# A change to a kernel

A Trainium2 kernel in raw Bass. Each change is traced through the code before it is run; then its result is given, and at the end why.

## The inputs

From the reference program:

~~~python
kernel_name = 'mk_macaron_d1_jaxref_r4_074989'
_drawn_inputs = setup_inputs
def setup_inputs(seed: int=0):
    np.random.seed(seed)
    _w = jnp.asarray
    def _L0_attn_setup():
        import jax, jax.numpy as jnp
        import numpy as np
        B, S, D, H = (4, 512, 256, 16)
        DH = D // H
        key = jax.random.key(seed)
        ks = jax.random.split(key, 9)
        sc = 0.02
        return {'x': jax.random.normal(ks[0], (B, S, D), jnp.float32), 'WQ': jax.random.normal(ks[1], (D, D), jnp.float32) * sc, 'bQ': jax.random.normal(ks[2], (D,), jnp.float32) * sc, 'WK': jax.random.normal(ks[3], (D, D), jnp.float32) * sc, 'bK': jax.random.normal(ks[4], (D,), jnp.float32) * sc, 'WV': jax.random.normal(ks[5], (D, D), jnp.float32) * sc, 'bV': jax.random.normal(ks[6], (D,), jnp.float32) * sc, 'WO': jax.random.normal(ks[7], (DH, D), jnp.float32) * sc, 'bO': jax.random.normal(ks[8], (D,), jnp.float32) * sc}
    _L0_attn_in = _L0_attn_setup()
    def _L0_ffn_setup():
        import jax, jax.numpy as jnp
        import numpy as np
        N_EXPERTS = 16
        TOP_K = 4
        HIDDEN = 256
        INTER = 128
        B, S = (2, 256)
        key = jax.random.key(seed)
        k1, k2, k3, k4, k5 = jax.random.split(key, 5)
        return {'hidden_states': jax.random.normal(k1, (B, S, HIDDEN), dtype=jnp.float32), 'gate_w': jax.random.normal(k2, (N_EXPERTS, HIDDEN), dtype=jnp.float32) * 0.02, 'w1': jax.random.normal(k3, (N_EXPERTS, HIDDEN, INTER), dtype=jnp.float32) * 0.02, 'w3': jax.random.normal(k4, (N_EXPERTS, HIDDEN, INTER), dtype=jnp.float32) * 0.02, 'w2': jax.random.normal(k5, (N_EXPERTS, INTER, HIDDEN), dtype=jnp.float32) * 0.02}
    _L0_ffn_in = _L0_ffn_setup()
    _d = {'L0_attn_x': _L0_attn_in['x'], 'L0_attn_WQ': _L0_attn_in['WQ'], 'L0_attn_bQ': _L0_attn_in['bQ'], 'L0_attn_WK': _L0_attn_in['WK'], 'L0_attn_bK': _L0_attn_in['bK'], 'L0_attn_WV': _L0_attn_in['WV'], 'L0_attn_bV': _L0_attn_in['bV'], 'L0_attn_WO': _L0_attn_in['WO'], 'L0_attn_bO': _L0_attn_in['bO'], 'L0_ffn_gate_w': _L0_ffn_in['gate_w'], 'L0_ffn_w1': _L0_ffn_in['w1'], 'L0_ffn_w3': _L0_ffn_in['w3'], 'L0_ffn_w2': _L0_ffn_in['w2']}
    _x0 = _d['L0_attn_x']
    _d['L0_attn_x'] = jax.random.normal(jax.random.fold_in(jax.random.key(seed), 1), (4, 1024, 256), dtype=_x0.dtype)
    del _x0
    return _d
def setup_inputs(seed=0):
    import zlib
    import numpy as np
    out = dict(_drawn_inputs(seed))
    spreads = {}
    factors = {'L0_attn_WQ': 8.0,
     'L0_attn_bQ': 8.0,
     'L0_attn_WK': 8.0,
     'L0_attn_bK': 8.0,
     'L0_attn_WV': 6.879,
     'L0_attn_bV': 8.0,
     'L0_attn_WO': 5.379,
     'L0_ffn_gate_w': 8.0,
     'L0_ffn_w1': 8.0,
     'L0_ffn_w3': 8.0,
     'L0_ffn_w2': 8.0}
    for name, (base, spread) in spreads.items():
        noise = np.random.default_rng([zlib.crc32(name.encode()), seed]).standard_normal(out[name].shape)
        drawn = base * np.exp(spread * noise) if base else spread * noise
        out[name] = jnp.asarray(drawn.astype(out[name].dtype))
    for name, factor in factors.items():
        out[name] = (out[name] * factor).astype(out[name].dtype)
    return out
~~~

## The kernel

This version passes the check below. Parts that the changes do not touch are left out, as marked.

~~~python
from contextlib import ExitStack
import concourse.bass as bass
from concourse import mybir
F32 = mybir.dt.float32
F32R = mybir.dt.float32r
BF16 = mybir.dt.bfloat16
ALU = mybir.AluOpType
ACT = mybir.ActivationFunctionType
AX = mybir.AxisListType
P = 128
B, S, D = 4, 1024, 256
TOKENS = B * S
# ... lines 13 to 15 left out
CHUNK = CHUNK_TILES * P
CHUNKS = TOKENS // CHUNK
# ... lines 18 to 21 left out
H, DH = 16, 16
QUAD = 4
QUADS = H // QUAD
QT = S // P
HALF = 512
# ... lines 27 to 29 left out
Q_PART = [0, 0, 1, 0, 2, 1]
K_PART = [0, 1, 0, 2, 0, 1]
SROWS = DH * len(Q_PART)
MROWS = 2
class Steps:
    def __init__(self, eng, sem):
        self.eng, self.sem, self.n, self.base = eng, sem, 0, 0
    def then(self, ins, alone=False):
# ... lines 38 to 40 left out
        if alone:
            self.eng.sem_inc(self.sem, 1)
            self.n += 1
class Norm:
    def __init__(self, nc, ctx, name):
        def sb(n, shape, dt):
            return ctx.enter_context(nc.sbuf_tensor(f"{name}_{n}", shape, dt))
        def sem(n):
            return ctx.enter_context(nc.semaphore(f"{name}_{n}"))
# ... lines 50 to 60 left out
        self.turned = ctx.enter_context(nc.psum_tensor(f"{name}_turned", [P, 2, HALF], F32))
# ... lines 62 to 68 left out
    def vector_stats(self, dve, steps, x_res, c, tiles):
        for j in tiles:
            ins = dve.bn_stats(self.stats[:, j, :], x_res[:, bass.ds(c * CHUNK_TILES + j, 1), :])
# ... lines 72 to 91 left out
    def vector_apply(self, dve, x_res, c, tiles):
        for j in tiles:
            dve.tensor_scalar(self.xn[:, j, :].rearrange("p (a d) -> p a d", a=1),
                              x_res[:, bass.ds(c * CHUNK_TILES + j, 1), :],
# ... lines 96 to 103 left out
    def scalar_start(self, act):
        act.sem_inc(self.xt_ready, 2)
    def scalar_copy(self, act, j, k):
        act.wait_ge(self.turned_ready, k * CHUNK_TILES + j + 1)
        act.activation(self.xt[:, :, j * P:(j + 1) * P],
                       self.turned[:, j % 2, 0:KT * P].rearrange("p (h t) -> p h t", h=KT),
                       ACT.Copy).then_inc(self.xt_ready, 1)
    def scalar_hi(self, act, k, par):
        act.wait_ge(self.xt_ready, (k + 1) * CHUNK_TILES + 2)
        act.activation(self.xt_hi[:, bass.ds(par, 1), :, :], self.xt[:, :, :].rearrange("p (a h) t -> p a h t", a=1),
                       ACT.Copy).then_inc(self.hi_ready, 1)
    def vector_lo(self, dve, k, par):
        dve.wait_ge(self.hi_ready, k + 1)
        dve.tensor_tensor(self.xt_lo[:, bass.ds(par, 1), :, :], self.xt[:, :, :].rearrange("p (a h) t -> p a h t", a=1),
                          self.xt_hi[:, bass.ds(par, 1), :, :].bitcast(F32), ALU.subtract).then_inc(self.lo_ready, 1)
def three_passes(pe, out, a_hi, a_lo, b_hi, b_lo, first, last):
    pe.matmul(out, a_hi, b_hi, start=first, stop=False)
    pe.matmul(out, a_lo, b_hi, start=False, stop=False)
    return pe.matmul(out, a_hi, b_lo, start=False, stop=last)
def ffn(nc, name, x_in, x_res, ident, gate_w, w1, w3, w2, out):
    with ExitStack() as ctx:
        def sb(n, shape, dt):
            return ctx.enter_context(nc.sbuf_tensor(f"{name}_{n}", shape, dt))
        def ps(n, shape):
            return ctx.enter_context(nc.psum_tensor(f"{name}_{n}", shape, F32))
        def sem(n):
            return ctx.enter_context(nc.semaphore(f"{name}_{n}"))
        norm = Norm(nc, ctx, f"{name}_norm")
# ... lines 132 to 155 left out
        o_ps = ps("o_ps", [P, 2, HALF])
        x_loaded = [sem(f"x_loaded{c}") for c in range(CHUNKS)] if x_in is not None else []
# ... lines 158 to 179 left out
        stored = sem("stored")
        block = ctx.enter_context(nc.Block())
        w_dmas = 2 * WGROUP + 1
        @block.sync
        def _(sp):
            def load_weights(g):
                if g >= 2:
                    sp.wait_ge(w_lo_ready, g - 1)
                n = KT * INTER
                for i, w in enumerate((w1, w3)):
                    for e in range(WGROUP):
                        sp.dma_start(w_stage[:, g % 2, e, i * n:(i + 1) * n].rearrange("p (k i) -> p k i", k=KT),
                                     w[g * WGROUP + e].rearrange("(k p) i -> p k i", p=P)).then_inc(w_loaded[g % 2], 16)
                es = slice(g * WGROUP, (g + 1) * WGROUP)
                sp.dma_start(w_stage[:, g % 2, :, 2 * n:], w2[es].rearrange("e p d -> p e d")).then_inc(w_loaded[g % 2], 16)
            sp.dma_start(gate_rows[:, :], gate_w).then_inc(gate_loaded, 16)
            if x_in is not None:
                x_view = x_in.rearrange("b (c j p) d -> (b c) p j d", p=P, j=CHUNK_TILES)
                sp.dma_start(x_res[:, 0:CHUNK_TILES, :], x_view[0]).then_inc(x_loaded[0], 16)
            load_weights(0)
            load_weights(1)
            if x_in is not None:
                for c in range(1, CHUNKS):
                    sp.dma_start(x_res[:, c * CHUNK_TILES:(c + 1) * CHUNK_TILES, :], x_view[c]).then_inc(x_loaded[c], 16)
            for g in range(2, E // WGROUP):
                load_weights(g)
            if out is not None:
                out_view = out.rearrange("b (c j p) d -> (b c) p j d", p=P, j=CHUNK_TILES)
                for c in range(CHUNKS):
                    sp.wait_ge(o_free[0], E * (c + 1) + 1)
                    sp.wait_ge(o_free[1], E * (c + 1) + 1)
                    sp.dma_start(out_view[c], x_res[:, c * CHUNK_TILES:(c + 1) * CHUNK_TILES, :]).then_inc(stored, 16)
                sp.wait_ge(stored, 16 * CHUNKS)
        @block.gpsimd
        def _(pool):
# ... lines 215 to 218 left out
            with pool.Fori(1, CHUNKS) as k:
# ... lines 220 to 224 left out
        def _(act):
            norm.scalar_start(act)
            act.sem_inc(g_free, 2)
            def prepare(k, par, e):
# ... lines 229 to 232 left out
                if e == 9:
                    act.wait_ge(logit_turned, k + 1)
                    act.activation(logit_t[:, :], norm.turned[:, 0, 0:P], ACT.Copy).then_inc(logit_copied, 1)
            def expert(n, par):
# ... lines 237 to 241 left out
                act.activation(act_hi[:, par, :], act_f[:, par, :], ACT.Copy).then_inc(act_hi_ready, 1)
            def cut_weights(g):
                act.wait_ge(w_loaded[g % 2], 16 * w_dmas * (g // 2 + 1))
                act.activation(w_hi[:, g * WGROUP:(g + 1) * WGROUP, :], w_stage[:, g % 2, :, :],
                               ACT.Copy).then_inc(w_hi_ready, 1)
# ... lines 247 to 252 left out
            def chunk(c, prep, first=False):
                for e in range(E):
                    expert(c * E + e, e % 2)
                    if first and e % WGROUP == 0 and e // WGROUP + 2 < E // WGROUP:
# ... lines 257 to 260 left out
            with act.Fori(1, CHUNKS - 1) as c:
                chunk(c, True)
            chunk(CHUNKS - 1, False)
        @block.vector
        def _(dve):
            steps = Steps(dve, steps_sem)
            dve.sem_inc(u_free, 2)
            dve.sem_inc(o_free[0], 1)
            dve.sem_inc(o_free[1], 1)
            dve.memset(ones[:, :], 1.0)
            steps.then(dve.memset(gate_t[:, :, :], 0.0))
            def router(k):
# ... lines 273 to 277 left out
                dve.sem_inc(logit_taken, 1)
# ... lines 279 to 295 left out
            def weigh_experts(par):
# ... lines 297 to 299 left out
                steps.then(dve.scalar_tensor_tensor(
                    score[:, bass.ds(par, 1), :, :].rearrange("p a j e -> p (a j) e"), expo[:, :, :], 0.5,
# ... lines 302 to 317 left out
            def add_half(n, c, par, e, half):
                dve.wait_ge(o_ready[half], n + 3)
                dve.wait_ge(o_free[half], n + 1)
                for j in (2 * half, 2 * half + 1):
                    xs = x_res[:, bass.ds(c * CHUNK_TILES + j, 1), :]
                    ins = dve.scalar_tensor_tensor(
                        xs, o_ps[:, half, (j % 2) * D:(j % 2 + 1) * D].rearrange("p (a d) -> p a d", a=1),
                        score[:, bass.ds(par, 1), j, e:e + 1].rearrange("p a b -> p (a b)"),
                        xs, ALU.mult, ALU.add)
                ins.then_inc(o_free[half], 1)
            def expert(n, par, before):
# ... lines 329 to 331 left out
                if before is not None:
# ... lines 333 to 337 left out
                if before is not None:
# ... lines 339 to 344 left out
            if x_in is not None:
# ... lines 346 to 357 left out
            def chunk(c, first, prep):
                at = steps.n
                for e in range(E):
# ... lines 361 to 363 left out
                    else:
                        before = None if first else (n - 1, c - 1, (c + 1) % 2, E - 1)
                    expert(n, e % 2, before)
                    if first and e % WGROUP == 0 and e // WGROUP + 2 < E // WGROUP:
                        cut_weights(e // WGROUP + 2)
                    if first and e == 0 and x_in is not None:
                        for i in range(1, CHUNKS):
# ... lines 371 to 375 left out
            with dve.Fori(1, CHUNKS - 1) as c:
# ... lines 377 to 380 left out
            chunk(CHUNKS - 1, False, False)
            n = CHUNKS * E
            for half in range(2):
                add_half(n - 1, CHUNKS - 1, (CHUNKS - 1) % 2, E - 1, half)
        @block.tensor
        def _(pe):
            pe.sem_inc(o_ready[0], 2)
            pe.sem_inc(o_ready[1], 2)
            pe.wait_ge(gate_loaded, 16)
            for h in range(KT):
                ins = pe.transpose(norm.turned[:, 0, h * E:(h + 1) * E], gate_rows[:, h * P:(h + 1) * P], ident[0:E, 0:E])
            ins.then_inc(gate_turned, 1)
            pe.wait_ge(gate_ready, 1)
            def prepare(k, e):
                if 3 <= e < 3 + CHUNK_TILES:
                    norm.tensor_turn(pe, ident, e - 3, k)
                if e == 8:
                    pe.wait_ge(norm.xt_ready, (k + 1) * CHUNK_TILES + 2)
                    for h in range(KT):
                        for j in range(CHUNK_TILES):
                            ins = pe.matmul(norm.turned[j * EPAD:(j + 1) * EPAD, 0, 0:P], gate_t[:, h, :],
                                            norm.xt[:, h, j * P:(j + 1) * P], start=(h == 0), stop=(h == KT - 1))
                    ins.then_inc(logit_turned, 1)
                if e == 10:
                    pe.wait_ge(logit_copied, k + 1)
                    pe.transpose(norm.turned[:, 1, 0:P], logit_t[:, :], ident[:, :]).then_inc(logit_ready, 1)
            def up(n, par, xpar, e, c):
                pe.wait_ge(w_hi_ready, e // WGROUP + 1)
                pe.wait_ge(w_lo_ready, e // WGROUP + 1)
                pe.wait_ge(norm.hi_ready, c + 1)
                pe.wait_ge(norm.lo_ready, c + 1)
                for i, (dst, free, ready) in enumerate(((g_ps, g_free, g_ready), (u_ps, u_free, u_ready))):
                    pe.wait_ge(free, n + 1)
                    for h in range(KT):
                        ws = slice((i * KT + h) * INTER, (i * KT + h + 1) * INTER)
                        xs = [t[:, bass.ds(xpar, 1), h, :].rearrange("p a t -> p (a t)") for t in (norm.xt_hi, norm.xt_lo)]
                        ins = three_passes(pe, dst[:, par, :], w_hi[:, e, ws], w_lo[:, e, ws],
                                           xs[0], xs[1], h == 0, h == KT - 1)
                    ins.then_inc(ready, 1)
            def down(n, par, e):
                pe.wait_ge(act_hi_ready, n + 1)
                pe.wait_ge(act_lo_ready, n + 1)
                for half in range(2):
                    pe.wait_ge(o_free[half], n + 1)
                    for j in (2 * half, 2 * half + 1):
                        ts = slice(j * P, (j + 1) * P)
                        ins = three_passes(pe, o_ps[:, half, (j % 2) * D:(j % 2 + 1) * D],
                                           act_hi[:, par, ts], act_lo[:, par, ts],
                                           w_hi[:, e, 2 * KT * INTER:], w_lo[:, e, 2 * KT * INTER:], True, True)
                    ins.then_inc(o_ready[half], 1)
            for e in range(E):
                prepare(0, e)
            def chunk(c, first, prep):
                for e in range(E):
                    n = c * E + e
                    up(n, e % 2, c % 2, e, c)
                    if e or not first:
                        down(n - 1, (e + 1) % 2, (e + E - 1) % E)
                    if prep:
                        prepare(c + 1, e)
            chunk(0, True, True)
            with pe.Fori(1, CHUNKS - 1) as c:
                chunk(c, False, True)
            chunk(CHUNKS - 1, False, False)
            down(CHUNKS * E - 1, (E - 1) % 2, E - 1)
class Rows:
    def __init__(self, nc, ctx, parts):
        self.nc, self.parts = nc, parts
# ... lines 449 to 461 stand in the diff
            return ctx.enter_context(nc.sbuf_tensor(f"proj_{n}", shape, dt))
        def sem(n):
            return ctx.enter_context(nc.semaphore(f"proj_{n}"))
        norm = Norm(nc, ctx, "proj_norm")
        w_stage = sb("w_stage", [P, 3, KT, D], F32)
        w_hi = sb("w_hi", [P, 3, KT, D], F32R)
        w_lo = sb("w_lo", [P, 3, KT, D], F32R)
        bias_cols = sb("bias_cols", [P, 2, KT], F32)
        bias_v = sb("bias_v", [P, 2, D], F32)
        whole = sb("whole", [P, 4, CHUNK], F32)
        rest = sb("rest", [P, 4, CHUNK], F32)
        cut = sb("cut", [P, 4, 3, CHUNK], BF16)
        qk_ps = ctx.enter_context(nc.psum_tensor("proj_qk_ps", [P, 4, HALF], F32))
        v_ps = ctx.enter_context(nc.psum_tensor("proj_v_ps", [P, 2, HALF], F32))
        loaded = sem("loaded")
        w_hi_ready = sem("w_hi_ready")
        w_lo_ready = sem("w_lo_ready")
        steps_sem = sem("steps")
        qk_ready = sem("qk_ready")
        whole_ready = sem("whole_ready")
        first_ready = sem("first_ready")
# ... lines 483 to 489 stand in the diff
        block = ctx.enter_context(nc.Block())
        @block.sync
        def _(sp):
            for i, w in enumerate(weights):
                sp.dma_start(w_stage[:, i, :, :], w.rearrange("(k p) n -> p k n", p=P)).then_inc(loaded, 16)
            with nc.allow_non_contiguous_dma(reason="two columns of biases"):
                for i in range(2):
# ... lines 497 to 504 stand in the diff
            first = S // CHUNK
            for c in range(first):
                store(c)
# ... lines 508 to 524 stand in the diff
                act.activation(cut[:, i, 1, :], rest[:, i, :], ACT.Copy).then_inc(second_ready, 1)
            def take(c, par, more):
                for i in range(4):
                    n = c * 4 + i
                    act.wait_ge(qk_ready, n + 1)
                    act.wait_ge(rest_ready, n + 1)
                    act.activation(whole[:, i, :], qk_ps[:, i, :], ACT.Identity,
                                   bias=bias_cols[:, i // 2, i % 2:i % 2 + 1]).then_inc(whole_ready, 1)
                    act.wait_ge(stored[i], 16 * (c + 1))
                    act.activation(cut[:, i, 0, :], qk_ps[:, i, :], ACT.Identity,
                                   bias=bias_cols[:, i // 2, i % 2:i % 2 + 1]).then_inc(first_ready, 1)
                    if more and i < 2:
                        norm.scalar_copy(act, 2 * i, c + 1)
                        norm.scalar_copy(act, 2 * i + 1, c + 1)
                    if more and i == 1:
                        norm.scalar_hi(act, c + 1, par)
                    if i:
                        second(c, i - 1)
                second(c, 3)
            act.wait_ge(loaded, 16 * loads)
            act.activation(w_hi[:, :, :, :], w_stage[:, :, :, :], ACT.Copy).then_inc(w_hi_ready, 1)
            for j in range(CHUNK_TILES):
                norm.scalar_copy(act, j, 0)
            norm.scalar_hi(act, 0, 0)
            with act.Fori(0, CHUNKS - 1) as c:
                take(c, (c + 1) % 2, True)
            take(CHUNKS - 1, None, False)
        @block.gpsimd
        def _(pool):
            norm.pool_start(pool)
            norm.pool_root(pool, 0)
            norm.pool_root(pool, 1)
            pool.sem_inc(rest_ready, 4)
            def take(c, norms):
                for i in range(4):
                    if norms and i == 2:
                        norm.pool_root(pool, c + 2)
                    n = c * 4 + i
                    pool.wait_ge(whole_ready, n + 1)
                    pool.wait_ge(first_ready, n + 5)
                    pool.wait_ge(third_ready, n + 1)
                    pool.tensor_tensor(rest[:, i, :], whole[:, i, :], cut[:, i, 0, :],
                                       ALU.subtract).then_inc(rest_ready, 1)
            with pool.Fori(0, CHUNKS - 2) as c:
                take(c, True)
            for c in (CHUNKS - 2, CHUNKS - 1):
                take(c, False)
        @block.vector
        def _(dve):
            steps = Steps(dve, steps_sem)
            dve.sem_inc(v_free, 2)
            dve.memset(v_res[:, :, :, DH:DH + 1], 1.0)
            def stats(k):
                norm.vector_stats(dve, steps, x_res, k, range(CHUNK_TILES))
            def apply(k):
                norm.vector_rstd(dve, steps, k)
                norm.vector_apply(dve, x_res, k, range(CHUNK_TILES))
            def third(c, i):
                dve.wait_ge(second_ready, c * 4 + i + 1)
                dve.tensor_tensor(cut[:, i, 2, :], rest[:, i, :], cut[:, i, 1, :],
                                  ALU.subtract).then_inc(third_ready, 1)
            def take_values(c, v):
                dve.wait_ge(v_ready, c * 2 + v + 1)
                dve.tensor_tensor(v_res[:, bass.ds(c * CHUNK_TILES + 2 * v, 2), :, 0:DH],
                                  v_ps[:, v, :].rearrange("p (j h d) -> p j h d", j=2, h=H),
                                  bias_v[:, :, :].rearrange("p j (h d) -> p j h d", h=H),
                                  ALU.add).then_inc(v_free, 1)
            dve.sem_inc(third_ready, 4)
# ... lines 593 to 616 left out
            with dve.Fori(0, CHUNKS - 2) as c:
# ... lines 618 to 620 left out
            chunk(CHUNKS - 2, (CHUNKS - 1) % 2, True, False)
            chunk(CHUNKS - 1, None, False, False)
        @block.tensor
        def _(pe):
            def project_chunk(c, more):
                pe.wait_ge(norm.hi_ready, c + 1)
                pe.wait_ge(norm.lo_ready, c + 1)
                xt = [[t[:, bass.ds(c % 2, 1), h, :].rearrange("p a t -> p (a t)") for t in (norm.xt_hi, norm.xt_lo)]
# ... lines 629 to 653 left out
            with pe.Fori(0, CHUNKS // 2 - 1) as pair:
# ... lines 655 to 657 left out
            for c in (CHUNKS - 2, CHUNKS - 1):
                project_chunk(c, c < CHUNKS - 1)
                values(c, c % 2)
def attention(nc, x_res, v_res, ident, ident_b, mask_qk, wo, bo, rows):
    with ExitStack() as ctx:
        def sb(n, shape, dt):
            return ctx.enter_context(nc.sbuf_tensor(f"attn_{n}", shape, dt))
        def ps(n, shape):
            return ctx.enter_context(nc.psum_tensor(f"attn_{n}", shape, F32))
        def sem(n):
            return ctx.enter_context(nc.semaphore(f"attn_{n}"))
        q_rows, k_rows, qk_loaded = rows.q, rows.k, rows.loaded
        v_now = sb("v_now", [P, QUADS, QT, QUAD * (DH + 1)], F32)
        PROB = [0, 1, 2, 0, 1, 2, 3, 4]
        prob = [sb(f"prob{i}", [P, QUAD, S - PROB.index(i) * P], F32) for i in range(max(PROB) + 1)]
        max_a = sb("max_a", [P, 2, QUAD, QT], F32)
        max_b = sb("max_b", [P, 2, QUAD, QT // 2], F32)
        neg_max = sb("neg_max", [QUAD * QT, P], F32)
        max_parts = sb("max_parts", [QUAD * QT, MROWS, P], BF16)
        o_sb = sb("o_sb", [P, S], F32)
        values = sb("values", [P, QT, QUAD, DH + 1], F32)
        inv = sb("inv", [P, QT, QUAD, 1], F32)
        weighted = sb("weighted", [P, QT, QUAD, DH], F32)
        pairs = sb("pairs", [P, QT, 2, DH], F32)
        z = sb("z", [P, QT, 32], F32)
        z_t = sb("z_t", [P, 2, P], F32)
        wo_block = sb("wo_block", [P, QT // 2, D], F32)
        a_ps = ps("a_ps", [P, 2, HALF])
        b_ps = ps("b_ps", [P, 2, S])
        o_ps = ps("o_ps", [P, S])
        wo_zeroed = sem("wo_zeroed")
        wo_loaded = sem("wo_loaded")
        ones_ready = sem("ones_ready")
        o_zeroed = sem("o_zeroed")
# ... lines 692 to 699 left out
        o_copied = sem("o_copied")
        inv_ready = sem("inv_ready")
        values_taken = sem("values_taken")
        max_ready = sem("max_ready")
        max_cut = sem("max_cut")
        max_loaded = sem("max_loaded")
        z_ready = sem("z_ready")
        z_turned = sem("z_turned")
        steps_sem = sem("steps")
        pool_steps_sem = sem("pool_steps")
        block = ctx.enter_context(nc.Block())
        slots = []
        for kt in range(QT):
            heads = 1 if kt < 4 else 2 if kt < 6 else 4
            slots += [(kt, h, heads) for h in range(0, QUAD, heads)]
        steps_n = len(slots)
        last_slot = [max(n for n, slot in enumerate(slots) if slot[0] == kt) for kt in range(QT)]
        banks = []
        for qt in reversed(range(QT)):
            keys = (qt + 1) * P
            for first in range(0, keys, HALF):
                width = min(HALF, keys - first)
                heads = HALF // width
                banks += [(qt, first, width, first + width == keys, h, heads) for h in range(0, QUAD, heads)]
        beside_n = [(n + 1) * len(banks) // steps_n - n * len(banks) // steps_n for n in range(steps_n)]
        AHEAD = 16
        early = sum(beside_n[AHEAD:])
        def beside(n):
            at = sum(beside_n[AHEAD:n]) if n >= AHEAD else early + sum(beside_n[:n])
            return banks[at:at + beside_n[n]], 2 if n >= AHEAD else 1
        QUARTER = HALF // 2
        def quarters(kt):
            qs = list(range(kt * P // QUARTER, S // QUARTER))
            return qs[1:] + qs[:1]
        WEIGH = [(6, 7, 8, 9), (10, 11, 12, 13), (14, 15, 16), (17, 18, 19), (20, 21), (22, 23), (24,), (25,)]
        LEAD = 12
        COPY_AT, TURN_AT, INVERT_AT, OUTPUT_AT = 3, 6, 7, 10
        lead_kts = sum(last < LEAD for last in last_slot)
        a_first = len(banks) + early + 1 + sum(beside_n[:LEAD])
        a_seq = QUADS * (len(banks) + 1) + 2 + QT // 2
        assert a_seq % 2 == 0
        b_unit = steps_n + 1
        assert b_unit * QUADS % 2 == 0
        def prob_at(kt, query):
            return query - PROB.index(PROB[kt]) * P
        class Ring:
            def __init__(self):
                self.base, self.n, self.odd = 0, 0, 0
            def take(self):
                bank, number = (self.odd + self.n) % 2, self.base + self.n
                self.n += 1
                return bank, number
            def sequence(self, b):
                self.base, self.n, self.odd = a_first + b * a_seq, 0, a_first % 2
        def b_place(b, q, n, first=False):
            at = q * b_unit + n - 1 + (n > TURN_AT) + (first and n <= TURN_AT)
            return at % 2, b * QUADS * b_unit + at
        def b_place_values(b, q, more):
            at = (q + 1) * b_unit + (TURN_AT if more else -1)
            return at % 2, b * QUADS * b_unit + at
        @block.sync
        def _(sp):
            def load_max(u, q):
                sp.wait_ge(max_cut, u + 1)
                for r in range(MROWS):
# ... lines 765 to 773 stand in the diff
                    if not last or q < QUADS - 1:
# ... lines 775 to 781 stand in the diff
        @block.gpsimd
        def _(pool):
# ... lines 784 to 789 stand in the diff
            pool.wait_ge(ones_ready, 1)
            def copy(b, q):
                pool.tensor_copy(v_now[:, q, :, :],
                                 v_res[:, bass.ds(b * QT, QT), q * QUAD:(q + 1) * QUAD, :]
                                 .rearrange("p t h d -> p t (h d)")).then_inc(v_copied, 1)
            def head_sum(b, q):
                pool.wait_ge(inv_ready, b * QUADS + q + 1)
                ins = pool.tensor_tensor(weighted[:, :, :, :], values[:, :, :, 0:DH],
                                         inv[:, :, :, :].broadcast_to([P, QT, QUAD, DH]), ALU.mult)
                ins.then_inc(values_taken, 1)
                pool.wait_ge(values_taken, b * QUADS + q + 2)
                steps.then(pool.tensor_tensor(pairs[:, :, :, :], weighted[:, :, 0:2, :], weighted[:, :, 2:4, :], ALU.add))
                if q == 0:
                    pool.wait_ge(z_turned, b + 1)
                    steps.then(pool.tensor_tensor(z[:, :, 0:DH], pairs[:, :, 0, :], pairs[:, :, 1, :], ALU.add))
                    return
                steps.then(pool.tensor_tensor(z[:, :, 0:DH], z[:, :, 0:DH], pairs[:, :, 0, :], ALU.add))
                ins = pool.tensor_tensor(z[:, :, 0:DH], z[:, :, 0:DH], pairs[:, :, 1, :], ALU.add)
                if q < QUADS - 1:
                    steps.then(ins)
                else:
                    ins.then_inc(z_ready, 1)
            def clear_masked(b, q, kt, first=False):
                b, q = b + q // QUADS, q % QUADS
                pool.wait_ge(b_free, b_place(b, q, last_slot[kt], first)[1] + 3)
                pool.sem_inc(mask_begun, 1)
                blocks = prob[PROB[kt]][:, :, prob_at(kt, kt * P):prob_at(kt, kt * P) + P]
                pool.affine_select(out=blocks, in_=blocks, compare_op=ALU.is_ge, fill=0.0, base=0,
                                   pattern=[[0, QUAD], [1, P]], channel_multiplier=-1).then_inc(masked, 1)
            for q in range(QUADS):
                copy(0, q)
            steps.then(pool.memset(z[:, :, :], 0.0))
            steps.then(pool.memset(z[:, :, DH:DH + 1], float(H)))
            def sequence(b, last):
                for q in range(QUADS):
                    more = not last or q < QUADS - 1
                    for kt in range(lead_kts, QT):
                        clear_masked(b, q, kt)
                    if more:
                        clear_masked(b, q + 1, 0)
                    if not last:
                        pool.wait_ge(pv_ready, (b * QUADS + q + 1) * QT + QT)
                        copy(b + 1, q)
                    head_sum(b, q)
                    if more:
                        for kt in range(1, lead_kts):
                            clear_masked(b, q + 1, kt)
            for kt in range(lead_kts):
                clear_masked(0, 0, kt, True)
            at = steps.n
            per = 2 + 3 * (QUADS - 2) + 2
            with pool.Fori(0, B - 1) as b:
                steps.base = b * per
                sequence(b, False)
                assert steps.n - at == per, (steps.n - at, per)
            steps.base = (B - 2) * per
            sequence(B - 1, True)
        @block.scalar
# ... lines 848 to 853 stand in the diff
                slot, number = b_place(b, q, n, first)
                act.wait_ge(b_ready, number + 1)
                if h == 0:
                    before = max((k for k in range(kt) if PROB[k] == PROB[kt]), default=None)
                    if before is None:
                        before = max(k for k in range(QT) if PROB[k] == PROB[kt]) - QT
                    act.wait_ge(pv_ready, (b * QUADS + q) * QT + before + 1 + QT)
                at = kt * P if heads == 1 else 0
                act.activation(prob[PROB[kt]][:, h:h + heads, prob_at(kt, kt * P):prob_at(kt, S)],
                               b_ps[:, slot, :].rearrange("p (h t) -> p h t", h=heads)[:, :, at:at + S - kt * P],
                               ACT.Exp, scale=float(DH) ** -0.5).then_inc(b_free, 1)
            def finish(b, q, n, more):
                u = b * QUADS + q
                if n == COPY_AT:
                    act.wait_ge(pv_ready, (u + 1) * QT + QT)
                    act.activation(o_sb[:, :], o_ps[:, :], ACT.Copy).then_inc(o_copied, 1)
                if n == TURN_AT:
                    slot, number = b_place_values(b, q, more)
                    act.wait_ge(b_ready, number + 1)
                    act.wait_ge(values_taken, u + 1)
                    act.activation(values[:, :, :, :],
                                   b_ps[:, slot, :].rearrange("p (t h r) -> p t h r", t=QT, h=QUAD)[:, :, :, 0:DH + 1],
                                   ACT.Copy).then_inc(b_free, 1)
            def sequence(b, last):
                for q in range(QUADS):
                    more = not last or q < QUADS - 1
                    for n in range(LEAD, steps_n):
                        exponentials(b, q, n)
                    for n in range(LEAD):
                        if more:
                            exponentials(b, q + 1, n)
                        finish(b, q, n, more)
            for n in range(LEAD):
                exponentials(0, 0, n, True)
            with act.Fori(0, B - 1) as b:
                sequence(b, False)
            sequence(B - 1, True)
        @block.vector
        def _(dve):
# ... lines 893 to 900 stand in the diff
                dve.wait_ge(a_ready, number + 1)
                dst = max_b[:, q % 2, h:h + heads, qt - QT // 2] if first else max_a[:, q % 2, h:h + heads, qt]
                dve.tensor_reduce(dst, a_ps[:, bank, 0:heads * keys].rearrange("p (h k) -> p h k", h=heads),
                                  AX.X, ALU.max).then_inc(a_free, 1)
            def join_maxima(q):
                dve.wait_ge(a_free, ring.base + ring.n + 2)
                dve.tensor_tensor(max_a[:, q % 2, :, QT // 2:], max_a[:, q % 2, :, QT // 2:], max_b[:, q % 2, :, :],
                                  ALU.max).then_inc(max_ready, 1)
            def cut_maxima():
                bank, number = ring.take()
                dve.wait_ge(a_ready, number + 1)
                ins = dve.tensor_scalar(neg_max[:, :], a_ps[0:QUAD * QT, bank, 0:P], -1.0, None, ALU.mult)
                ins.then_inc(a_free, 1)
                dve.wait_ge(a_free, number + 3)
                steps.then(dve.tensor_copy(max_parts[:, 0, :], neg_max[:, :]))
                dve.tensor_tensor(max_parts[:, 1, :], neg_max[:, :], max_parts[:, 0, :], ALU.subtract).then_inc(max_cut, 1)
            def invert(b, q, more):
                dve.wait_ge(b_free, b_place_values(b, q, more)[1] + 3)
                dve.wait_ge(values_taken, b * QUADS + q + 1)
                dve.reciprocal(inv[:, :, :, :], values[:, :, :, DH:DH + 1]).then_inc(inv_ready, 1)
            def take_z():
                for i in range(2):
                    bank, number = ring.take()
                    dve.wait_ge(a_ready, number + 1)
                    ins = dve.tensor_copy(z_t[:, i, :], a_ps[:, bank, 0:P])
                    ins.then_inc(a_free, 1)
                dve.wait_ge(a_free, number + 3)
                dve.sem_inc(z_turned, 1)
            def add_output(b):
                for i in range(QT // 2):
                    bank, number = ring.take()
                    dve.wait_ge(a_ready, number + 1)
                    xs = x_res[:, bass.ds(b * QT + 2 * i, 2), :]
                    dve.tensor_tensor(xs, xs, a_ps[:, bank, :].rearrange("p (j d) -> p j d", j=2),
                                      ALU.add).then_inc(a_free, 1)
            for item in banks:
                query_maxima(item, 0)
            join_maxima(0)
            for i, item in enumerate(banks[:early]):
                query_maxima(item, 1)
                if i == 1:
                    cut_maxima()
            def step(q, n, more, more2):
                items, ahead = beside(n)
                if more if ahead == 1 else more2:
                    for item in items:
                        query_maxima(item, q + ahead)
                if more and n == AHEAD - 1:
                    join_maxima(q + 1)
                if more and n == AHEAD + 1:
                    cut_maxima()
            for n in range(LEAD):
                step(0, n, True, True)
            def sequence(b, last):
                ring.sequence(b)
                for q in range(QUADS):
                    more = not last or q < QUADS - 1
                    more2 = not last or q < QUADS - 2
                    for n in range(LEAD, steps_n):
                        step(q, n, more, more2)
                    for n in range(LEAD):
                        if more:
                            step(q + 1, n, more2, None)
                        if n == INVERT_AT:
                            invert(b, q, more)
                        if q == QUADS - 1 and n == OUTPUT_AT:
# ... lines 967 to 978 left out
        def _(pe):
            ring = Ring()
            pe.sem_inc(pv_ready, QT)
            def query_major(item, q):
                qt, first, keys, diagonal, h0, heads = item
# ... lines 984 to 986 left out
                for i in range(heads):
                    end = (i + 1) * keys
                    ins = pe.matmul(a_ps[:, bank, i * keys:end], q_rows[q][0:SROWS, h0 + i, qt * P:(qt + 1) * P],
                                    k_rows[q][0:SROWS, h0 + i, first:first + keys], start=True, stop=not diagonal)
# ... lines 991 to 994 left out
            def key_major(b, q, n, part, first=False):
                kt, h0, heads = slots[n]
                slot, number = b_place(b, q, n, first)
                if part == 0:
                    pe.wait_ge(b_free, number + 1)
                depth = SROWS + MROWS
                if heads == 1:
                    at = max(part * HALF, kt * P)
                    products = [(h0, at, (part + 1) * HALF, at)]
                else:
                    products = [(h0 + i, kt * P, S, i * S // heads) for i in range(part * heads // 2, (part + 1) * heads // 2)]
# ... lines 1006 to 1008 left out
                if part == 1:
                    ins.then_inc(b_ready, 1)
            def weigh(b, q, n, first=False):
                u = b * QUADS + q
                for kt, places in enumerate(WEIGH):
# ... lines 1014 to 1017 left out
                    if n == places[0]:
                        pe.wait_ge(b_free, b_place(b, q, last_slot[kt], first)[1] + 3)
# ... lines 1020 to 1024 left out
                    for h in range(QUAD):
                        ins = pe.matmul(o_ps[32 * h:32 * h + DH + 1, at:end],
                                        v_now[:, q, kt, h * (DH + 1):(h + 1) * (DH + 1)],
# ... lines 1028 to 1032 left out
            def turn_maxima(u, q):
# ... lines 1034 to 1036 left out
                pe.transpose(a_ps[0:QUAD * QT, bank, 0:P], max_a[:, q % 2, :, :].rearrange("p h t -> p (h t)"),
# ... lines 1038 to 1053 left out
            def output(b):
                pe.wait_ge(z_turned, b + 2)
                for i in range(QT // 2):
                    bank, number = ring.take()
                    pe.wait_ge(a_free, number + 1)
                    pe.matmul(a_ps[:, bank, :], z_t[:, i // 2, :],
                              wo_block[:, 2 * (i % 2):2 * (i % 2) + 2, :].rearrange("p j d -> p (j d)"),
                              start=True, stop=True).then_inc(a_ready, 1)
            def step(b, q, n, more, more2, first=False):
# ... lines 1063 to 1068 left out
                elif n == AHEAD:
                    pe.wait_ge(qk_loaded[(q + 2) % QUADS], rows.load_incs * (b + 1 + (q + 2) // QUADS))
                for part in range(2):
                    for item in items[part:part + 1]:
                        query_major(item, q + ahead)
                    key_major(b, q, n, part, first)
# ... lines 1075 to 1078 left out
                weigh(b, q, n, first)
            pe.wait_ge(qk_loaded[0], rows.load_incs)
            for item in banks:
                query_major(item, 0)
            pe.wait_ge(qk_loaded[1], rows.load_incs)
            for i, item in enumerate(banks[:early]):
# ... lines 1085 to 1088 left out
            pe.wait_ge(o_zeroed, 1)
# ... lines 1090 to 1112 left out
def constants(nc, ident, ident_b, mask_qk):
    with ExitStack() as ctx:
        filled = ctx.enter_context(nc.semaphore("filled"))
        made = ctx.enter_context(nc.semaphore("made"))
        block = ctx.enter_context(nc.Block())
# ... lines 1118 to 1129 left out
def program(nc, x, wq, bq, wk, bk, wv, bv, wo, bo, gate_w, w1, w3, w2, out):
    with ExitStack() as ctx:
        def sb(n, shape, dt):
            return ctx.enter_context(nc.sbuf_tensor(n, shape, dt))
# ... lines 1134 to 1139 left out
        parts = nc.dram_tensor("qk_parts", [2, 3, D, TOKENS], BF16, kind="Internal").ap()
        with nc.sbuf_tensor("v_res", [P, TILES, H, DH + 1], F32) as v_res:
            with ExitStack() as rows_ctx:
                rows = Rows(nc, rows_ctx, parts)
                project(nc, x_res, v_res, ident, (wq, wk, wv), (bq, bk, bv), parts, rows)
                attention(nc, x_res, v_res, ident, ident_b, mask_qk, wo, bo, rows)
# ... lines 1146 to 1148 left out
def kernel(**inputs):
# ... lines 1150 to 1159 left out
    args.append(nc.dram_tensor("out_0_dram", (B, S, D), F32, kind="ExternalOutput").ap())
# ... lines 1161 to 1163 left out
~~~

## The check

Each version is built for the chip and then run in the instruction-level simulator with its race detector on. The run must end, and the outputs must be finite and agree with the reference within bounds. A version can fail by a data race, a semaphore race, a deadlock, NaN or inf, wrong values, a read of memory that it has not written, or a refusal by the build. The simulator fills memory that was never written with NaN and refuses most reads of bytes that still belong to an earlier tile. The race detector takes semaphore waits and drains, with what follows from them, as order. Queue order serves between TensorE's matmuls and transposes, except in the row-tile case below; on another engine it does not order a compute instruction's write after an earlier compute instruction's read, whatever the distance. It also counts as data races, when nothing orders them, two engines on one PSUM bank and 32-partition quadrant, reads included; two matmuls from different row tiles of one tiling mode into one bank and quadrant; and two Pool instructions in which different Q7 cores both read or both write the same 16 partitions, the cores being counted from each operand's start partition. A wait on an engine's compute instruction covers its earlier compute instructions. Most reads of SBUF or PSUM bytes last written under another tensor's name are refused, padding included.

## Change 1, to the kernel above

~~~diff
--- before.py
+++ after.py
@@ -449,13 +449,16 @@
         self.q = [ctx.enter_context(nc.sbuf_tensor(f"q_rows{q}", [P, QUAD, S], BF16)) for q in range(QUADS)]
         self.k = [ctx.enter_context(nc.sbuf_tensor(f"k_rows{q}", [P, QUAD, S], BF16)) for q in range(QUADS)]
         self.loaded = [ctx.enter_context(nc.semaphore(f"qk_loaded{q}")) for q in range(QUADS)]
-        self.load_incs = 16 * (len(K_PART) + len(Q_PART))
-    def load(self, sp, b, q):
-        for rows, i, order in ((self.k, 1, K_PART), (self.q, 0, Q_PART)):
-            for g, part in enumerate(order):
-                src = self.parts[i, part, q * QUAD * DH:(q + 1) * QUAD * DH, bass.ds(b * S, S)]
-                sp.dma_start(rows[q][g * DH:(g + 1) * DH, :, :],
-                             src.rearrange("(h d) t -> d h t", d=DH)).then_inc(self.loaded[q], 16)
+        self.stored = [ctx.enter_context(nc.semaphore(f"parts_stored{i}")) for i in range(4)]
+        self.load_dmas = len(K_PART) + len(Q_PART)
+        self.load_incs = 16 * self.load_dmas
+    def load(self, sp, b, q, which):
+        for g in which:
+            rows, i, order = (self.k, 1, K_PART) if g < len(K_PART) else (self.q, 0, Q_PART)
+            g %= len(K_PART)
+            src = self.parts[i, order[g], q * QUAD * DH:(q + 1) * QUAD * DH, bass.ds(b * S, S)]
+            sp.dma_start(rows[q][g * DH:(g + 1) * DH, :, :],
+                         src.rearrange("(h d) t -> d h t", d=DH)).then_inc(self.loaded[q], 16)
 def project(nc, x_res, v_res, ident, weights, biases, parts, rows):
     with ExitStack() as ctx:
         def sb(n, shape, dt):
@@ -483,7 +486,7 @@
         rest_ready = sem("rest_ready")
         second_ready = sem("second_ready")
         third_ready = sem("third_ready")
-        stored = [sem(f"stored{i}") for i in range(4)]
+        stored = rows.stored
         v_ready = sem("v_ready")
         v_free = sem("v_free")
         loads = 3 + 2 + 2
@@ -497,8 +500,10 @@
                     sp.dma_start(bias_cols[:, i, :], biases[i].rearrange("(k p) -> p k", p=P)).then_inc(loaded, 16)
             for i in range(2):
                 sp.dma_start(bias_v[:, i, :], biases[2].rearrange("(a d) -> a d", a=1).broadcast_to([P, D])).then_inc(loaded, 16)
-            def store(c):
+            def store(c, load=None):
                 for i in range(4):
+                    if load is not None and i:
+                        rows.load(sp, 0, load, range(4 * i - 4, 4 * i))
                     sp.wait_ge(third_ready, c * 4 + i + 5)
                     sp.dma_start(parts[i // 2, :, (i % 2) * P:(i % 2 + 1) * P, bass.ds(c * CHUNK, CHUNK)]
                                  .rearrange("r p t -> p r t"), cut[:, i, :, :]).then_inc(stored[i], 16)
@@ -508,17 +513,14 @@
             for i in range(4):
                 sp.wait_ge(stored[i], 16 * (first + 1))
             for c in range(first, first + QUADS):
-                store(c)
-                rows.load(sp, 0, c - first)
+                store(c, c - first)
             with sp.Fori(first + QUADS, CHUNKS) as c:
                 store(c)
-            for i in range(4):
-                sp.wait_ge(stored[i], 16 * (CHUNKS + 1))
         @block.scalar
         def _(act):
             norm.scalar_start(act)
-            for s in stored:
-                act.sem_inc(s, 16)
+            for done in stored:
+                act.sem_inc(done, 16)
             act.sem_inc(first_ready, 4)
             def second(c, i):
                 act.wait_ge(rest_ready, c * 4 + i + 5)
@@ -765,9 +767,12 @@
                     sp.dma_start(q_rows[q][SROWS + r:SROWS + r + 1, :, :].rearrange("p h (t c) -> p (h t) c", c=P),
                                  max_parts[:, r, :]).then_inc(max_loaded, 16)
             sp.wait_ge(wo_zeroed, 1)
+            sp.wait_ge(o_zeroed, 1)
             for j in range(QT // 2):
                 sp.dma_start(wo_block[32 * j:32 * j + DH, j, :], wo).then_inc(wo_loaded, 16)
                 sp.dma_start(wo_block[32 * j + DH:32 * j + DH + 1, j, :], bo.rearrange("(a d) -> a d", a=1)).then_inc(wo_loaded, 16)
+            for stored in rows.stored:
+                sp.wait_ge(stored, 16 * (CHUNKS + 1))
             load_max(0, 0)
             def sequence(b, last):
                 for q in range(QUADS):
@@ -775,7 +780,7 @@
                         load_max(b * QUADS + q + 1, (q + 1) % QUADS)
                     if not last:
                         sp.wait_ge(b_ready, b_place(b, q, steps_n - 1)[1] + 1)
-                        rows.load(sp, b + 1, q)
+                        rows.load(sp, b + 1, q, range(rows.load_dmas))
             with sp.Fori(0, B - 1) as b:
                 sequence(b, False)
             sequence(B - 1, True)
@@ -784,6 +789,7 @@
             steps = Steps(pool, pool_steps_sem)
             pool.sem_inc(z_turned, 1)
             pool.sem_inc(values_taken, 1)
+            pool.memset(wo_block[:, :, :], 0.0).then_inc(wo_zeroed, 1)
             for q in range(QUADS):
                 ins = pool.memset(k_rows[q][SROWS:SROWS + MROWS, :, :], 1.0)
             ins.then_inc(ones_ready, 1)
@@ -848,6 +854,8 @@
         def _(act):
             act.sem_inc(b_free, 2)
             act.sem_inc(o_copied, 1)
+            act.wait_ge(wo_zeroed, 1)
+            act.activation(o_ps[:, :], wo_block[:, :, :].rearrange("p j d -> p (j d)"), ACT.Copy).then_inc(o_zeroed, 1)
             def exponentials(b, q, n, first=False):
                 kt, h, heads = slots[n]
                 b, q = b + q // QUADS, q % QUADS
@@ -893,8 +901,6 @@
             steps = Steps(dve, steps_sem)
             ring = Ring()
             dve.sem_inc(a_free, 2)
-            dve.memset(wo_block[:, :, :], 0.0).then_inc(wo_zeroed, 1)
-            dve.memset(o_ps[:, :], 0.0).then_inc(o_zeroed, 1)
             def query_maxima(item, q):
                 qt, first, keys, _, h, heads = item
                 bank, number = ring.take()
~~~

### Trace

1. Hunks in order.
 - `Rows`: adds four semaphores `parts_stored0..3` and `load_dmas`. `load` takes a list `which` of DMA numbers.
 - `project`: `stored` becomes `rows.stored`.
 - `store(c, load)`: puts slices of `rows.load` before stores 1, 2 and 3.
 - End of the project `sync` stream: the four waits `stored[i] >= 16 * (CHUNKS + 1)` go. On ACT only a loop variable is renamed.
 - Attention `sync`: adds a wait on `o_zeroed`, then the four `stored` waits after the `wo`/`bo` DMAs. The later load passes `range(rows.load_dmas)`.
 - Attention Pool: `memset(wo_block)` comes first. ACT: waits `wo_zeroed`, copies `wo_block` to `o_ps`, increments `o_zeroed`. DVE loses both memsets.

2. Load numbering. `K_PART` and `Q_PART` have 6 entries each, so `load_dmas` = 12 and `load_incs` = 192 as before. `range(4*i-4, 4*i)` for i = 1, 2, 3 gives 0..3, 4..7, 8..11. For g = 5 the row set is `k` with index 5. For g = 6 it is `q`, and `g %= 6` gives 0. Case g = 11 gives `q`, index 5. Each row group 0..95 is loaded once, and `loaded[q]` reaches 192.

3. Do the early loads read stored `parts`? Full columns 0..1023 are needed, which are chunks 0 and 1 (`CHUNK` = `HALF` = 512, since `whole[:, i, :]` takes `qk_ps[:, i, :]`; `CHUNKS` = 8). ACT gives 16 to each semaphore, the two stores give 32 more, and `sp.wait_ge(stored[i], 16 * (first + 1))` asks for 48. Stores for c = 2..5 write columns from 1024 on. The interleaving neither overlaps them nor adds a wait that ACT, Pool or DVE must meet, so no cycle arises.

4. Semaphore counts. ACT waits `16*(c+1)` before rewriting `cut[:, i, 0, :]`: c = 0 is met by 16, c = 3 by 64, c = 7 by 128. The next store on that semaphore comes after `third_ready`, which follows that ACT write, so one DMA per semaphore is in flight. The final value is 144 = 16 * 9, which the moved wait asks for. The semaphores live in `Rows`, whose context spans both phases, and are not recycled.

5. `o_ps` zeroing. `wo_block` is `[P, 4, 256]`, 1024 fp32, equal to `o_ps` `[P, 1024]`. An fp32 ACT write to PSUM is legal, and the Pool memset is in SBUF. Pool increments `wo_zeroed`, ACT waits for it, and PE still has `pe.wait_ge(o_zeroed, 1)`. SP waits both before the `wo` DMAs overwrite what ACT reads. `wo_zeroed` depends on nothing from SP, so this does not hang. DVE loses no wait with the removed memsets.

6. Does data in DRAM `parts` stay safe? The first attention load, for b = 1, follows `load_max` in SP order and so follows the four `stored` waits. This closes for DRAM.

7. Who protects the SBUF source of the last stores? They read `proj_cut`, as in `.rearrange("r p t -> p r t"), cut[:, i, :, :]).then_inc(stored[i], 16)`. `proj_cut` belongs to project's `ExitStack`. After that closes, its bytes can be given to attention's tensors, which are allocated above the same `Rows` tensors. Before the change SP held the block open until the four increments arrived. Now SP can leave as soon as store c = 7, i = 3 is issued. The Trainium skill's DMA page says that only the full completion increment shows the data has landed, with about 2 µs of fixed cost, so issue is not completion.

8. Do attention's early writes land on `proj_cut`? Bytes per partition from the common base, attention side:
 - `v_now` 4*8*68*4 = 8704.
 - `prob0..4`: 16384 + 14336 + 12288 + 4096 + 2048 = 49152, reaching 57856.
 - `max_a` 256, `max_b` 128, `neg_max` 512, `max_parts` 512: 59264.
 - `o_sb` 4096: 63360. `values` 2176: 65536. `inv` 128: 65664. `weighted` 2048: 67712. `pairs` 1024: 68736.
 - `z` 68736..69760. `z_t` to 70784. `wo_block` 70784..74880.

9. Project side. `Norm`'s declarations are left out, but their uses fix the large ones: `xn` 4096, `xt` 4096, `xt_hi` 8192, `xt_lo` 8192, together 24576, plus small statistics of unknown size, a few hundred bytes e. Then `w_stage`, `w_hi`, `w_lo` 18432, `bias_cols` 16, `bias_v` 2048, `whole` 8192, `rest` 8192. `cut` starts at 61456 + e and is 12288 long, ending at 73744 + e. Its slice i = 3 is the last 3072 bytes, 70672 + e to 73744 + e.

10. That lies across `wo_block` at 70784..74880. `z` at 68736..69760 lies in slice i = 2, 67600 + e to 70672 + e. To move `cut` clear of `wo_block`, e would have to pass 13 KiB, which no printed use of `Norm` suggests. The placement of freed bytes by the allocator is taken as stack-like; padding moves the numbers by tens of bytes only.

11. Follow the order. The first new Pool data instruction is `pool.memset(wo_block[:, :, :], 0.0)`, preceded by two semaphore increments only. It waits for no `stored`. SP's `sp.wait_ge(stored, 16 * (CHUNKS + 1))` is in the same block, after SP itself waited for `wo_zeroed` and `o_zeroed`, so the memset necessarily comes before that wait. Whatever the block boundary makes engines do, SP's instruction stream has only issued the DMA. The last store of `cut[:, 3]` may still be reading when Pool writes zeros there. The pair is a DMA read and a Pool write with no increment between them.

12. Are other early writes guarded? `max_a` and `max_parts` stay below 59264, under `cut`. Writes to `prob` follow `b_ready`; the PE wait on the loaded maxima is among the left-out lines, but `prob` ends at 57856, also under `cut`. `v_now` lies over `Norm` tensors whose engine uses ended with the block. The `wo` DMAs into `wo_block` also precede the `stored` waits, a second instance of the same hazard, as is the `z` memset.

13. Weighing. Counts, load slices, `o_ps` zeroing and DRAM order hold. The removed end-of-block waits also protected `cut` against reuse, and the moved ones come too late for `wo_block`. The forecast is a data race between the store of `cut[:, 3]` in chunk 7 and Pool's memset. What remains uncertain is the hidden `Norm` sizes and whether a block's end itself waits for DMAs; the Trainium skill does not say.

Verdict before the run: it fails with a data race (chance of passing: 17 in 100).

### Result

The version read memory that it had not written, or went out of bounds.

~~~text
RuntimeError: Attempt to read data for sbuf tensor proj_cut (id: 70) accessed memory that's potentially conflicting with
  - attn_wo_block (line 666, 
~~~

## Trying a fix

Step 11 found this: the last stores still read `proj_cut` when Pool's memset claims `attn_wo_block`, the two names in the message, which is cut after "line 666, ". The four waits must precede that memset; placed there, they also cover the `z` memset and the `wo` DMAs of step 12.

~~~diff
--- before.py
+++ after.py
@@ -790,4 +790,6 @@
             pool.sem_inc(z_turned, 1)
             pool.sem_inc(values_taken, 1)
+            for done in rows.stored:
+                pool.wait_ge(done, 16 * (CHUNKS + 1))
             pool.memset(wo_block[:, :, :], 0.0).then_inc(wo_zeroed, 1)
             for q in range(QUADS):
~~~

Pool now writes nothing before all four semaphores reach 144, and SP and ACT inherit that order through `wo_zeroed`. The stores were issued in the previous block, so no cycle arises. DVE stays ahead of the waits: its early `max_a`, `max_b`, `neg_max` and `max_parts` end at 59264, below `cut` at 61456 or more. The risk is that placement, which rests on hidden `Norm` sizes, or a second hidden fault. Chance of passing: 85 in 100.

The patched version failed with a data race.

~~~text
RaceCondition: Serialization hazard (Pool instruction with Q7 core 6 writing SBUF partitions 96-111 then Pool instruction with Q7 core 0 writing SBUF partitions 96-111): the earlier instruction is Pool instruction #71 and engine Pool is only synchronized with Pool instructions through #70 when the current instruction issues; two Q7 cores both reading, or both writing, the same 16 SBUF partitions at the same time can corrupt data and hang the Pool engine (seen on trn2 hardware). Make the Pool engine wait for the earlier instruction's completion before it issues the current one.
Earlier instruction:
I-5055 :  PL Memset wait:S[parts_stored3]>=144 out=[dt.float32@attn_wo_block_set:[[1024, 128], [1, 1024]]] mode=Const constant=0  update:S[attn_wo_zeroed]++1
Current instruction:
I-5056 :  PL Memset out=[dt.bfloat16@k_rows0_set+393216:[[4096, 2], [1, 4096]]] mode=Const constant=16256 
~~~

### A second try, on top of the first

The first fault is gone: instruction I-5055 waits for `parts_stored3` at 144 and no conflict over `proj_cut` is reported. A second fault, hidden behind it, now shows. Change 1 put the 128-partition `wo_block` memset on Pool directly before the `k_rows` memsets at `SROWS`, which is 16 * 6 = 96. Cores count from an operand's start partition, so partitions 96-111 belong to core 6 in I-5055 and to core 0 in I-5056, and nothing makes Pool wait between them. The repair can supply a Pool wait on `wo_zeroed` before the loop over `k_rows`. The four `k_rows` memsets share start partition 96 and so agree on their cores, and `pool.wait_ge(ones_ready, 1)` already separates them from the copies into `v_now`, which start at partition 0. No other such pair is printed in the change.

~~~diff
--- before.py
+++ after.py
@@ -793,4 +793,5 @@
                 pool.wait_ge(done, 16 * (CHUNKS + 1))
             pool.memset(wo_block[:, :, :], 0.0).then_inc(wo_zeroed, 1)
+            pool.wait_ge(wo_zeroed, 1)
             for q in range(QUADS):
                 ins = pool.memset(k_rows[q][SROWS:SROWS + MROWS, :, :], 1.0)
~~~

The memset itself raises `wo_zeroed` to 1, its only printed increment, so the new wait orders Pool instruction 71 before every `k_rows` memset and cannot deadlock. It adds no count that another engine must meet. SP and ACT still read the same value. What remains is a third fault further on, such as DVE's unguarded early maxima meeting `proj_cut` if the hidden sizes place it lower than counted. Chance of passing: 86 in 100.

The patched version passed the check.

The check confirms that the four waits on `rows.stored` and the wait on `wo_zeroed` together clear both refusals; the patched version was not run on a chip. The four waits mend the first fault and the wait on `wo_zeroed` mends the second, so this is a cure. Given up is the overlap of the last stores with Pool's start, with the `wo` loads and with ACT's zeroing of `o_ps`. The early maxima on PE and DVE stay unguarded by `stored`. The safety of DVE's writes from `proj_cut` rests on layout, which depends on the left-out `Norm` sizes.

## Why change 1 failed

Deciding rule, from the check: most reads of SBUF or PSUM bytes last written under another tensor's name are refused. Before the change, `sp.wait_ge(stored[i], 16 * (CHUNKS + 1))` at the end of project's SP stream kept the block open until the stores had landed.

The second rule, also from the check: two Pool instructions in which different Q7 cores both read or both write the same 16 partitions need a wait or an explicit drain between them. It is a real hazard on trn2 too. Before the change DVE did the `wo_block` memset.

A chip can be harmed by the first fault: the DMA page makes only the full increment proof that a DMA is done, so the store may send overwritten values to `parts`.

The trace in hindsight. Steps 7 to 11 reached the cause, and their byte sums recount correctly. Step 13 forecast "a data race between the store of `cut[:, 3]` in chunk 7 and Pool's memset" and never held the pair against the check's rule on bytes last written under another tensor's name. `proj_cut` and `attn_wo_block` are different names on the same bytes, so the refusal was readable beforehand.

Step 5 missed the second fault. It looked at who waits for `wo_zeroed` but not at the memset's neighbour on Pool, `pool.memset(k_rows[q][SROWS:SROWS + MROWS, :, :], 1.0)`, which writes partitions 96 and 97 from another start partition. Step 12's further instances, the `z` memset and the `wo` DMAs, are covered in the patched version by the waits at the head of Pool's stream.

To carry over. When waits on DMA stores move out of the scope that owns their SBUF source, find every write to the reused bytes that is not ordered after those waits, and hold it against the rule on tensor names as well as the race rules. When an instruction moves to Pool, compare its start partition with that of every Pool instruction, before or after it, that reads or writes the same partitions with no wait that orders the two.
